# A change to a kernel

A Trainium2 kernel in raw Bass. Each change is traced through the code before it is run; then its result is given, and at the end why.

## The kernel

This version passes the check below. Parts that the changes do not touch are left out, as marked.

~~~python
import numpy as np
import concourse.bass as bass
from concourse import mybir
from contextlib import ExitStack
F32 = mybir.dt.float32
F16 = mybir.dt.float16
I32 = mybir.dt.int32
U32 = mybir.dt.uint32
ALU = mybir.AluOpType
ACT = mybir.ActivationFunctionType
AX = mybir.AxisListType
P = 128
NB, NTOK, D = 8, 256, 192
NT = NB * NTOK // P
ROWS = NB * NTOK
D1 = D - P
EMB, GP, CH = 64, 16, 3
HD = 16
NH, NH0 = D // HD, P // HD
HW = HD + 1
ND0 = NH0 * HW
NDW = NH * HW
QW = 2 * P
NE, TOPK, HID = 16, 4, 384
QT = ROWS // P
# ... lines 26 to 37 stand in the diff
SQ = 2.0 ** 9
LN_EPS, RMS_EPS, ATT_EPS = 1e-5, 1e-5, 1e-6
LIMIT, ALPHA = 7.0, 1.702
# ... lines 41 to 70 stand in the diff
        WA = sb("WA", [P, 2 * (QW + 2 * D) + 2 * D])
# ... lines 72 to 74 left out
        GW = sb("GW", [P, 2, NE])
# ... lines 76 to 82 stand in the diff
        mark = [0]
        def carve(shape, dt=F32, parts=P):
            n = 1
            for k in shape:
                n *= k
            words = n if dt != F16 else n // 2
            a = mark[0]
            mark[0] += words
            assert mark[0] <= RW, mark[0]
            v = R[0:parts, a:a + words]
            if dt != F32:
                v = v.bitcast(dt)
            if len(shape) == 1:
                return v
            names = "abcde"[:len(shape)]
            return v.rearrange("p (" + " ".join(names) + ") -> p " + " ".join(names),
                               **{names[k]: shape[k] for k in range(len(shape))})
# ... lines 100 to 134 left out
            return G1w, raw_c15, raw_d15
# ... lines 136 to 142 stand in the diff
        tail = mark[0]
        hnT = carve([2, 3, 256], F16)
        ek, rk, phk = carve([2, D]), carve([2, D]), carve([2, 2, D])
        vx = carve([2, 2, NDW])
# ... lines 147 to 179 stand in the diff
        bank = [pairs[(k + 1) // 2 % 4][:, (k + 1) % 2, :] for k in range(8)]
# ... lines 181 to 187 left out
        s_aw = sem("s_attention_weights_loaded")
        s_raw = [sem(f"s_expert_loaded{e}") for e in range(NE)]
        s_dup = sem("s_high_tails_doubled")
# ... lines 191 to 193 left out
        s_ms = sem("s_constants_set")
        s_h = sem("s_h_matmul"); s_he = sem("s_h_copied")
        s_dv = sem("s_vector_chain")
        s_hn = sem("s_hn"); s_hh = sem("s_hn_high"); s_hr = sem("s_hn_rows"); s_hnt = sem("s_hn_transposed"); s_hnte = sem("s_hnT_copied")
        s_kv = sem("s_kv"); s_q = sem("s_q"); s_ke = sem("s_k_parts"); s_qe = sem("s_q_parts")
        s_phk = sem("s_phi_k"); s_phq = sem("s_phi_q")
# ... lines 200 to 216 stand in the diff
        s_fin = sem("s_final")
        block = ctx.enter_context(nc.Block())
        def wait(eng, s, v):
# ... lines 220 to 225 stand in the diff
            sp.dma_start(C32[:, :], c32).then_inc(s_c, 16)
            sp.dma_start(C16[:, :], c16).then_inc(s_c, 16)
            sp.dma_start(srow_raw[:, :], sraw).then_inc(s_c, 16)
# ... lines 229 to 238 left out
            sp.dma_start(GB[:, :], gb).then_inc(s_aw, 16)
            sp.dma_start(WO[:, 0, :], wo[0:P, :]).then_inc(s_aw, 16)
            sp.dma_start(WO[0:D1 + 1, 1, :], wo[P:D + 1, :]).then_inc(s_aw, 16)
            load_expert(NE - 3)
            load_expert(NE - 2)
# ... lines 244 to 292 stand in the diff
            po.wait_ge(s_z, 1)
            po.memset(CT1[D1:D1 + 1, :], 1.0).then_inc(s_ms, 1)
            po.wait_ge(s_ms, 1)
            po.wait_ge(s_idx, 16)
            def take(dst, src, col, s):
                po.indirect_dma_start(out=dst, out_offset=None, in_=src,
                                      in_offset=bass.IndirectOffsetOnAxis(ap=idx_sb[:, col:col + 1], axis=0)).then_inc(s, 16)
# ... lines 300 to 303 left out
            for k in range(2):
# ... lines 305 to 360 stand in the diff
            po.wait_ge(s_fin, 16)
        chain = {}
        def link(eng, ins):
            chain["n"] = chain.get("n", 0) + 1
            ins.then_inc(s_dv, 1)
            eng.wait_ge(s_dv, chain["n"])
        @block.vector
        def _(ve):
# ... lines 369 to 430 left out
            ve.scalar_tensor_tensor(out=GS16[0:D1, 3, :], in0=GS[0:D1, 1, :], scalar=SQ, in1=GS16[0:D1, 2, :],
                                    op0=ALU.mult, op1=ALU.subtract).then_inc(s_al, 1)
# ... lines 433 to 435 left out
            copy_x0(1)
# ... lines 437 to 449 stand in the diff
                    ve.wait_ge(s_he, t // 2 + 1)
                    ins = ve.bn_stats(bst[:, t, :], h_all[:, t, :])
                link(ve, ins)
                for t in range(t0, t1):
# ... lines 454 to 460 stand in the diff
                for j in range(2):
# ... lines 462 to 500 left out
            def second_statistics(b):
# ... lines 502 to 507 left out
                ve.wait_ge(s_h2, b + 1)
# ... lines 509 to 514 stand in the diff
                wait(ve, s_th, b)
                for j in range(2):
                    ins = ve.tensor_scalar(tp[:, j, :], h_all[:, 2 * b + j, :], mv2[:, 2 * b + j, 0:1],
                                           rr[:, p, 1, j:j + 1], ALU.subtract, ALU.mult)
# ... lines 519 to 525 stand in the diff
                ve.wait_ge(s_ga, b + 1)
                ve.scalar_tensor_tensor(out=g_all[:, 2 * b:2 * b + 2, :],
                                        in0=bank[7][:, 384:416].rearrange("p (t e) -> p t e", t=2), scalar=1.0 / SQ,
                                        in1=GB[:, :].rearrange("p (t e) -> p t e", t=1).broadcast_to([P, 2, NE]),
                                        op0=ALU.mult, op1=ALU.add).then_inc(s_gc, 1)
            full = [P, 2, TOPK, NE]
            def choose(b):
# ... lines 533 to 543 left out
                link(ve, ve.tensor_tensor(oh[:, p], iota16.rearrange("p (a k e) -> p a k e", a=1, k=1).broadcast_to(full),
                                          ixf[:, :, :].rearrange("p t (k e) -> p t k e", e=1).broadcast_to(full), ALU.is_equal))
# ... lines 546 to 551 stand in the diff
                link(ve, ve.tensor_reduce(es[:, :], ew[:, p, :, :], AX.X, ALU.add))
                link(ve, ve.reciprocal(es[:, :], es[:, :]))
                link(ve, ve.scalar_tensor_tensor(out=ew[:, p, :, :], in0=ew[:, p, :, :], scalar=1.0 / (SA * S2),
                                                 in1=es[:, :].rearrange("p (t k) -> p t k", k=1).broadcast_to([P, 2, TOPK]),
# ... lines 556 to 602 stand in the diff
                if s + 2 < NB:
# ... lines 604 to 609 left out
                divide(s)
# ... lines 611 to 617 stand in the diff
                if s >= 2:
# ... lines 619 to 622 left out
                    choose(s - 2)
# ... lines 624 to 651 stand in the diff
            link(ve, ve.tensor_tensor_scan(cnt[:, 2, :], ones16[:, 0:NE], cnt[:, 1, :], 0.0, ALU.mult, ALU.add))
# ... lines 653 to 673 stand in the diff
# ... lines 674 to 697 left out
        def _(ac):
# ... lines 699 to 746 left out
            ac.activation(GS16[:, 2, :], GS[:, 1, :], ACT.Copy, scale=SQ).then_inc(s_ah, 1)
            high(13)
            high(14)
# ... lines 750 to 762 stand in the diff
                wait(ac, s_hnt, b - 1)
                ac.activation(hr[:, p, :, 0:D], hn, ACT.Copy).then_inc(s_hh, 1)
# ... lines 765 to 785 left out
            def copy_attT(b):
                ac.wait_ge(s_att_t, b + 1)
                wait(ac, s_o, b)
                ac.activation(attT[:, 0, :], bank[6][:, 0:256], ACT.Copy)
                ac.activation(attT[0:D1, 1, :], bank[6][0:D1, 256:512], ACT.Copy).then_inc(s_att, 1)
# ... lines 791 to 799 stand in the diff
                wait(ac, s_ga, b - 1)
                ac.activation(tpT[:, p, :, :].rearrange("p c n -> p (c n)"), tptb, ACT.Copy).then_inc(s_tpte, 1)
            def base(b):
# ... lines 803 to 806 left out
                ins.then_inc(s_base, 1)
# ... lines 808 to 824 stand in the diff
# ... lines 825 to 830 left out
# ... lines 831 to 852 stand in the diff
                ac.wait_ge(s_tr, t + 1)
                ac.activation(Ct[:, p, :, :], trs[p][:, 0:384].rearrange("p (c t) -> p c t", c=3), ACT.Copy)
                ac.activation(Cb[0:D1, p, :], trs[p][0:D1, 128:256], ACT.Copy).then_inc(s_tc, 1)
            def sigmoid(t):
                p = t % 2
                ac.wait_ge(s_l1, t + 1)
                ac.activation(sg[:, p, :], bank[1 + 2 * p][:, 0:HID], ACT.Sigmoid, scale=ALPHA / S1).then_inc(s_sg, 1)
            def high_half(t):
                p = t % 2
# ... lines 862 to 868 stand in the diff
                ac.activation(yv[:, t % 4, :], bank[5][:, 0:D], ACT.Copy,
                              scale=Gr32[:, t % RING, bass.ds(e + D, 1)]).then_inc(s_y, 1)
# ... lines 871 to 880 left out
        def _(pe):
# ... lines 882 to 915 left out
            for k in range(2):
                pe.wait_ge(s_by, 3 + k)
                for q in range(2):
# ... lines 919 to 925 left out
# ... lines 926 to 932 stand in the diff
                for j in range(2):
                    t = slice(P * (2 * b + j), P * (2 * b + j + 1))
                    o = bank[4 + b % 4][:, D * j:D * (j + 1)]
# ... lines 936 to 945 stand in the diff
                wait(pe, s_hnte, b)
# ... lines 947 to 951 left out
            def tp_transposes(b):
                p = b % 2
                pe.wait_ge(s_row, b + 1)
                wait(pe, s_gc, b)
# ... lines 956 to 962 stand in the diff
                pe.wait_ge(s_hnte, b + 1)
                wait(pe, s_ke, b)
# ... lines 965 to 985 left out
            def state(b):
# ... lines 987 to 993 stand in the diff
                    mm(a, phk[:, p, j, 0:P], vx[:, p, j, 0:ND0], start=False, stop=j == 1)
# ... lines 995 to 1039 left out
            def keep_busy(n):
                for _ in range(n):
                    mm(bank[1], ident16, W2s[:, 0, 0, 0:512], start=True, stop=True)
            def ranks(b):
# ... lines 1044 to 1051 left out
                mm(o[:, NE:2 * NE], ones16, Mx[:, 2 * b, :], start=False, stop=True).then_inc(s_rp, 1)
# ... lines 1053 to 1073 stand in the diff
# ... lines 1074 to 1077 left out
                    tp_transposes(s - 2)
# ... lines 1079 to 1086 stand in the diff
                if s >= 2:
# ... lines 1088 to 1091 left out
            project(NB - 1)
# ... lines 1093 to 1120 stand in the diff
                pe.wait_ge(s_gr[t % RING], 16 * (t // RING + 1))
                wait(pe, s_tc, t - 1)
                for c in range(3):
# ... lines 1124 to 1130 stand in the diff
                e = experts[t]
                pe.wait_ge(s_tc, t + 1)
                wait(pe, s_u, t - 1)
# ... lines 1134 to 1172 left out
def kernel(x, L0_tok_W0, L0_tok_b0, L0_tok_W1, L0_tok_b1, L0_tok_W2, L0_tok_b2, L0_tok_Wf, L0_tok_bf,
# ... lines 1174 to 1185 left out
# ... lines 1186 to 1192 stand in the diff
# ... lines 1193 to 1208 left out
    sraw = _np.stack([ns[0:P], _np.concatenate([tail, one[0, D1:]]),
# ... lines 1210 to 1232 stand in the diff
    m1c = _np.concatenate([m1[:, P:D], b1[:, None], b1[:, None], pat, b2r, b2r], axis=1)
# ... lines 1234 to 1242 left out
    p1 = _np.tile(interpolation(64), (2, 1))
    m16 = interpolation(16)
# ... lines 1245 to 1254 stand in the diff
           for k, v in arrays.items()}
# ... lines 1256 to 1259 left out
~~~

## The check

Each version is built for the chip and then run in the instruction-level simulator with its race detector on. The run must end, and the outputs must be finite and agree with the reference within bounds. A version can fail by a data race, a semaphore race, a deadlock, NaN or inf, wrong values, a read of memory that it has not written, or a refusal by the build. The simulator fills memory that was never written with NaN and refuses most reads of bytes that still belong to an earlier tile. The race detector takes semaphore waits and drains, with what follows from them, as order. Queue order serves between TensorE's matmuls and transposes, except in the row-tile case below; on another engine it does not order a compute instruction's write after an earlier compute instruction's read, whatever the distance. It also counts as data races, when nothing orders them, two engines on one PSUM bank and 32-partition quadrant, reads included; two matmuls from different row tiles of one tiling mode into one bank and quadrant; and two Pool instructions in which different Q7 cores both read or both write the same 16 partitions, the cores being counted from each operand's start partition. A wait on an engine's compute instruction covers its earlier compute instructions. Most reads of SBUF or PSUM bytes last written under another tensor's name are refused, padding included.

## Change 1, to the kernel above

~~~diff
--- before.py
+++ after.py
@@ -26,12 +26,11 @@
 TILES = ROWS * TOPK // P + NE - 1
 STEPS = TILES
 RING = 8
-AHEAD = 6
-TAB = STEPS + 1
 ROWC = D1 + 5
-CAP = 2048
+CAP = ROWS + P
 HC = HID // P
-ROWT = D + D + 2 * NE
+ROWW = D + NE + 1
+BUFS = 4
 S1 = 2.0 ** 9
 S2 = 2.0 ** 9
 SA = 2.0 ** 9
@@ -41,30 +40,29 @@
 SIGMAX = float(1.0 / (1.0 + np.exp(-np.float64(LIMIT * ALPHA))))
 MAGIC = 1597463007.0
 def build(nc, x0, x1, x2, idx, w0t, w1t, w2t, wft, bcol, wqk, wo, gw, gb, m1a, m1c, m2, sraw,
-          c32, c16, p1, p2, out):
+          c32, c16, p1, p2, pads, out):
     with ExitStack() as ctx:
         def sb(name, shape, dt=F32):
             return ctx.enter_context(nc.sbuf_tensor(name, shape, dt))
         def sem(name):
             return ctx.enter_context(nc.semaphore(name))
-        t_dram = nc.dram_tensor("t_dram", [ROWS + P, ROWT // 2], F32, kind="Internal").ap()
+        xs = nc.dram_tensor("xs", [NE * CAP + P, ROWW], F32, kind="Internal").ap()
         acc_odd = nc.dram_tensor("acc_odd", [ROWS + P, D], F32, kind="Internal").ap()
         W1s = sb("W1s", [P, NE, 4, 2 * HID], F16)
         W2s = sb("W2s", [P, NE, 2, HC * D], F16)
-        C32 = sb("C32", [P, 128 + ND0 + 16 + 2 + NT + NE + 1])
-        C16 = sb("C16", [P, 128 * 3 + 256 + ND0 + 2 * NE + P], F16)
+        C32 = sb("C32", [P, 128 + ND0 + 16 + 2 + NE])
+        C16 = sb("C16", [P, 128 * 3 + ND0 + 2 * NE + P], F16)
         srow_raw = sb("srow_raw", [P, 4])
         srow = sb("srow", [P, 3])
         ident, bmask = C32[:, 0:128], C32[:, 128:128 + ND0]
         c0 = 128 + ND0
-        iota16, pcol, pcol_pad, idv = (C32[:, c0:c0 + NE], C32[:, c0 + 16:c0 + 17], C32[:, c0 + 17:c0 + 18],
-                                       C32[:, c0 + 18:c0 + 18 + NT])
-        emask, jcol = C32[:, c0 + 18 + NT:c0 + 18 + NT + NE], C32[:, c0 + 18 + NT + NE:c0 + 19 + NT + NE]
-        ident16, ustrict, ones16, iota256 = C16[:, 0:128], C16[:, 128:256], C16[:, 256:384], C16[:, 384:640]
-        den16 = C16[:, 640:640 + ND0]
-        base16 = C16[:, 640 + ND0:640 + ND0 + 2 * NE]
-        bcol16 = C16[0:ROWC, 640 + ND0 + 2 * NE:640 + ND0 + 2 * NE + P]
-        idx_sb = sb("idx_sb", [P, 42], I32)
+        iota16, pcol, offcol, capb = (C32[:, c0:c0 + NE], C32[:, c0 + 16:c0 + 17], C32[:, c0 + 17:c0 + 18],
+                                      C32[:, c0 + 18:c0 + 18 + NE])
+        ident16, ustrict, ones16 = C16[:, 0:128], C16[:, 128:256], C16[:, 256:384]
+        den16 = C16[:, 384:384 + ND0]
+        base16 = C16[:, 384 + ND0:384 + ND0 + 2 * NE]
+        bcol16 = C16[0:ROWC, 384 + ND0 + 2 * NE:384 + ND0 + 2 * NE + P]
+        idx_sb = sb("idx_sb", [P, 42 + NT], I32)
         WF0 = sb("WF0", [P, D])
         WF1 = sb("WF1", [D1 + 1, D])
         BC = sb("BC", [P, 2])
@@ -76,7 +74,7 @@
         GS = sb("GS", [P, 2, NE])
         GS16 = sb("GS16", [P, 4, NE], F16)
         GB = sb("GB", [P, NE])
-        lz = sb("lz", [P, 208])
+        lz = sb("lz", [P, D])
         h_all = sb("h_all", [P, NT, D])
         RW = 11136
         R = sb("R", [P, RW])
@@ -136,7 +134,7 @@
         mark[0] = 0
         bst, mv, mv2 = carve([NT, 6]), carve([NT, 2]), carve([NT, 2])
         rs1, ve1 = carve([NT]), carve([NT])
-        nw = carve([3, NT])
+        nw = carve([NT])
         vv, rr = carve([2, 2, 2]), carve([2, 2, 2])
         nw2 = carve([2, 3, 4])
         hn, hr = carve([2, D]), carve([2, 2, 2 * D], F16)
@@ -147,33 +145,29 @@
         eq, rq, phq = carve([2 * 256]), carve([2 * 256]), carve([2, 256])
         kvm = carve([NDW])
         assert mark[0] <= RW - 2 * ROWS
-        rows32 = carve([2, 2, D])
-        rows = rows32.rearrange("p s t n -> p (s t n)").bitcast(F16).rearrange("p (s t n) -> p s t n", s=2, t=2)
+        rowb = carve([BUFS, 2, ROWW])
+        rows = rowb.rearrange("p s t n -> p (s t n)").bitcast(F16).rearrange("p (s t n) -> p s t n", s=BUFS, t=2)
         att, zz = carve([2, D]), carve([2, 2 * NH])
         attT = carve([2, 256])
         tp = carve([2, D])
-        tpT = carve([2, 3, 256], F16)
         g_all = carve([NT, NE])
-        Boh = WA[:, 0:1024].bitcast(F16).rearrange("p (n c) -> p n c", n=8)
+        tpT = WA[:, 0:768].bitcast(F16).rearrange("p (s c n) -> p s c n", s=2, c=3)
         oh = WA[:, 1024:1280].rearrange("p (s t k e) -> p s t k e", s=2, t=2, k=TOPK)
-        Aoh = carve([8, P], F16)
         mx8, ix8 = carve([2, 8]), carve([2, 8], U32)
         ixf, ew, es = carve([2, TOPK]), carve([2, 2, TOPK]), carve([2])
-        ohw, combs = carve([2, TOPK, NE]), carve([2, 2, NE])
+        ohw = carve([2, TOPK, NE])
         Mx, Mall = carve([NT, NE], F16), carve([NB, NE], F16)
-        sl_i, sl, slf = carve([3, 8], I32), carve([2, 8], F16), carve([8])
-        Lsum = carve([2 * P])
+        sl_i = carve([BUFS, 8], I32)
         mark[0] = tail
-        cnt_i, cnt, tt_e = carve([NE], I32), carve([5, NE]), carve([4])
-        Sel, lpad, LiT = carve([2, TAB], F16), carve([TAB]), carve([2 * P], F16)
+        cnt_i, cnt, tt_e = carve([NE], I32), carve([6, NE]), carve([6])
         mark[0] = 4 * D
         Ct, Cb = carve([2, 3, P], F16), carve([2, P], F16, parts=67)
         sg, lin, uu, av = (carve([2, HID]) for _ in range(4))
         ah, al = carve([2, HID], F16), carve([2, HID], F16)
         yv = carve([4, D])
-        Li = sb("Li", [P, TAB], I32)
-        tab = sb("tab", [1, P], I32)
-        Grw = carve([RING * ROWT // 2])
+        tab = sb("tab", [1, 2, P], I32)
+        prow = sb("prow", [1, NE], I32)
+        Grw = carve([RING * ROWW])
         Gr = Grw.bitcast(F16).rearrange("p (s n) -> p s n", s=RING)
         Gr32 = Grw.rearrange("p (s n) -> p s n", s=RING)
         pairs = [ctx.enter_context(nc.psum_tensor(f"pair{k}", [P, 2, 512], F32)) for k in range(4)]
@@ -200,17 +194,17 @@
         s_stt = sem("s_state"); s_kvm = sem("s_state_masked"); s_nd = sem("s_num_den"); s_atr = sem("s_att_rows"); s_att_t = sem("s_att_transposed")
         s_att = sem("s_attT_copied"); s_o = sem("s_attention_out"); s_h2 = sem("s_h2")
         s_tp = sem("s_tp"); s_th = sem("s_high_rows"); s_tpt = sem("s_tp_transposed"); s_tpte = sem("s_tpT_copied")
-        s_ga = sem("s_gate"); s_row = sem("s_rows_ready"); s_rowd = [sem(f"s_rows_stored{k}") for k in range(2)]
+        s_ga = sem("s_gate"); s_row = sem("s_rows_ready")
         s_z = sem("s_zero_rows"); s_zd = sem("s_zeros_stored")
-        s_mv = sem("s_second_statistics"); s_rr = sem("s_second_roots"); s_po = sem("s_gpsimd_chain")
+        s_mv = sem("s_second_statistics"); s_rr = sem("s_second_roots")
         s_gs = sem("s_gate_weights_scaled"); s_gc = sem("s_gates_copied"); s_ah = sem("s_attention_weights_high"); s_al = sem("s_attention_weights_low")
-        s_nx = sem("s_top_negated"); s_ex = sem("s_top_exp"); s_cb = sem("s_comb_ready"); s_cbd = [sem(f"s_comb_stored{k}") for k in range(2)]
+        s_nx = sem("s_top_negated"); s_ex = sem("s_top_exp"); s_cb = sem("s_comb_ready")
         s_mr = sem("s_members"); s_ma = sem("s_members_summed"); s_rp = sem("s_rank"); s_ru = sem("s_rank_used"); s_sl = sem("s_slots")
-        s_oha = sem("s_onehot_tile"); s_ohs = sem("s_onehot_scaled"); s_ohb = sem("s_onehot_row"); s_ohu = sem("s_onehot_used")
-        s_sel = sem("s_selection"); s_la = sem("s_list_added"); s_li = sem("s_list_selected")
+        s_idr = sem("s_row_numbers"); s_sct = [sem(f"s_rows_scattered{k}") for k in range(BUFS)]
+        s_cn = sem("s_counts"); s_pr = sem("s_pad_starts"); s_pad = sem("s_pads_stored")
         s_base = sem("s_base"); s_based = sem("s_base_stored")
         s_tabt = sem("s_table_columns"); s_tabp = sem("s_table_row"); s_tab = sem("s_table_ready")
-        s_gr = [sem(f"s_tile_gathered{k}") for k in range(RING)]
+        s_gr = [sem(f"s_tile_loaded{k}") for k in range(RING)]
         s_tr = sem("s_tile_transposed"); s_tc = sem("s_tile_copied"); s_l1 = sem("s_hidden"); s_sg = sem("s_sigmoid")
         s_lin = sem("s_linear_clipped"); s_u = sem("s_gated"); s_a = sem("s_a"); s_at = sem("s_a_transposed"); s_ahi = sem("s_a_high"); s_alo = sem("s_a_low")
         s_l2 = sem("s_y"); s_y = sem("s_y_weighted"); s_sc = [sem(f"s_scattered{k}") for k in range(2)]
@@ -220,6 +214,11 @@
             if v > 0:
                 eng.wait_ge(s, v)
         NCONST = 3 * 16
+        def store_pads(eng, experts):
+            eng.wait_ge(s_pr, 1)
+            for e in experts:
+                a = eng.value_load(prow[0:1, e:e + 1], min_val=0, max_val=NE * CAP - P)
+                eng.dma_start(xs[bass.ds(a, P), :], pads).then_inc(s_pad, 16)
         @block.sync
         def _(sp):
             sp.dma_start(idx_sb[:, :], idx).then_inc(s_idx, 16)
@@ -244,49 +243,27 @@
             sp.wait_ge(s_by, 2)
             sp.wait_ge(s_x, 6)
             load_expert(NE - 1)
+            sp.wait_ge(s_lo, NE)
+            sp.dma_start(W1s[D1:P, :, 2, :], W1s[0:D1, :, 2, :]).then_inc(s_dup, 16)
             sp.wait_ge(s_z, 1)
             for t in range(NT + 1):
-                sp.dma_start(acc_odd[t * P:(t + 1) * P, :], lz[:, 0:D]).then_inc(s_zd, 16)
-            sp.dma_start(out[ROWS:ROWS + P, :], lz[:, 0:D]).then_inc(s_zd, 16)
-            sp.dma_start(t_dram[ROWS:ROWS + P, :], lz[:, 0:ROWT // 2]).then_inc(s_zd, 16)
-            sp.wait_ge(s_lo, NE)
-            sp.dma_start(W1s[D1:P, :, 2, :], W1s[0:D1, :, 2, :]).then_inc(s_dup, 16)
-            tv = t_dram[0:ROWS, :].rearrange("(t p) n -> p t n", p=P)
+                sp.dma_start(acc_odd[t * P:(t + 1) * P, :], lz[:, :]).then_inc(s_zd, 16)
+            sp.dma_start(out[ROWS:ROWS + P, :], lz[:, :]).then_inc(s_zd, 16)
+            sp.dma_start(xs[NE * CAP:NE * CAP + P, :], pads).then_inc(s_pad, 16)
             ov = out[0:ROWS, :].rearrange("(t p) n -> p t n", p=P)
-            for b in range(NB + 1):
-                if b < NB:
-                    sp.wait_ge(s_row, b + 1)
-                    sp.dma_start(tv[:, 2 * b:2 * b + 2, 0:D], rows32[:, b % 2, :, :]).then_inc(s_rowd[b % 2], 16)
-                    sp.wait_ge(s_base, b + 1)
-                    sp.dma_start(ov[:, 2 * b:2 * b + 2, :], h_all[:, 2 * b:2 * b + 2, :]).then_inc(s_based, 16)
-                if b >= 1:
-                    c = b - 1
-                    sp.wait_ge(s_cb, c + 1)
-                    sp.dma_start(tv[:, 2 * c:2 * c + 2, D:D + NE], combs[:, c % 2, :, :]).then_inc(s_cbd[c % 2], 16)
-        def roots(eng, b, then):
-            p = b % 2
-            var, mean = mv2[:, 2 * b:2 * b + 2, 1], mv2[:, 2 * b:2 * b + 2, 0]
-            f = "p a t -> p (a t)"
-            y, v = rr[:, p, :, :].rearrange(f), vv[:, p, :, :].rearrange(f)
-            s0, s1, s2 = nw2[:, p, 0, :], nw2[:, p, 1, :], nw2[:, p, 2, :]
-            then(eng.tensor_scalar(vv[:, p, 0, :], var, LN_EPS, None, ALU.add))
-            then(eng.tensor_scalar(s0[:, 0:2], vv[:, p, 0, :], RMS_EPS, None, ALU.mult))
-            then(eng.tensor_tensor(vv[:, p, 1, :], s0[:, 0:2], var, ALU.add))
-            then(eng.tensor_scalar(y.bitcast(I32), v.bitcast(I32), -0.5, MAGIC, ALU.mult, ALU.add))
-            for _ in range(3):
-                then(eng.tensor_tensor(s0, y, y, ALU.mult))
-                then(eng.tensor_tensor(s1, s0, v, ALU.mult))
-                then(eng.tensor_scalar(s2, s1, -0.5, 1.5, ALU.mult, ALU.add))
-                then(eng.tensor_tensor(y, y, s2, ALU.mult))
-            then(eng.tensor_tensor(s0[:, 0:2], mean, rr[:, p, 0, :], ALU.mult))
-            eng.tensor_scalar(s1[:, 0:2], s0[:, 0:2], -1.0, None, ALU.mult)
-            eng.tensor_scalar(s2[:, 0:2], rr[:, p, 0, :], 1.0, None, ALU.add).then_inc(s_rr, 1)
-        def onehot_row(eng, b):
-            eng.wait_ge(s_sl, b + 1)
-            wait(eng, s_ohu, b)
-            for n in range(8):
-                ins = eng.tensor_scalar(Boh[:, n, :], iota256, slf[:, n:n + 1], None, ALU.is_equal)
-            ins.then_inc(s_ohb, 1)
+            for b in range(NB):
+                sp.wait_ge(s_base, b + 1)
+                sp.dma_start(ov[:, 2 * b:2 * b + 2, :], h_all[:, 2 * b:2 * b + 2, :]).then_inc(s_based, 16)
+            store_pads(sp, range(0, NE // 2))
+            sp.wait_ge(s_tab, 1)
+            sp.wait_ge(s_pad, 16 * (NE + 1))
+            for k in range(BUFS):
+                sp.wait_ge(s_sct[k], 16 * 8 * NB // BUFS)
+            for t in range(STEPS):
+                off = sp.value_load(tab[0:1, 1, t:t + 1], min_val=0, max_val=NE * CAP)
+                if t >= RING:
+                    sp.wait_ge(s_sc[t % 2], 16 * ((t - RING) // 2 + 1))
+                sp.dma_start(Gr32[:, t % RING, :], xs[bass.ds(off, P), :]).then_inc(s_gr[t % RING], 16)
         @block.gpsimd
         def _(po):
             po.memset(lz[:, :], 0.0).then_inc(s_z, 1)
@@ -305,56 +282,37 @@
                 for j in range(16):
                     q = 16 * k + j
                     take(G0w[:, 24 * q:24 * (q + 1)], x0, q, s_g0[k])
-            po.wait_ge(s_he, NB)
+            po.wait_ge(s_h, 1)
+            po.wait_ge(s_lo, NE)
             po.memset(vx[:, :, :, :], 1.0).then_inc(s_ms, 1)
             po.wait_ge(s_ms, 2)
+            po.wait_ge(s_h, NB)
             po.memset(attT[D1:D1 + 1, 1, :], 1.0).then_inc(s_ms, 1)
             po.wait_ge(s_ms, 3)
             po.memset(Mall[:, 0, :], 0.0).then_inc(s_ma, 1)
-            def members(b):
-                po.wait_ge(s_mr, b + 1)
-                po.wait_ge(s_ma, 2 * b + 1)
-                po.tensor_tensor(Mall[:, b + 1, :], Mall[:, b, :], Mx[:, 2 * b, :], ALU.add).then_inc(s_ma, 1)
-                po.wait_ge(s_ma, 2 * b + 2)
-                po.tensor_tensor(Mall[:, b + 1, :], Mall[:, b + 1, :], Mx[:, 2 * b + 1, :], ALU.add).then_inc(s_ma, 1)
-            links = [0]
-            def then(ins):
-                links[0] += 1
-                ins.then_inc(s_po, 1)
-                po.wait_ge(s_po, links[0])
-            for s in range(1, NB + 1):
-                b = s - 1
-                po.wait_ge(s_mv, b + 1)
-                wait(po, s_row, b - 1)
-                wait(po, s_base, b - 1)
-                roots(po, b, then)
-                if s >= 3:
-                    members(s - 3)
-                    onehot_row(po, s - 3)
-            members(NB - 2)
-            onehot_row(po, NB - 2)
+            for b in range(NB):
+                q = b % BUFS
+                po.wait_ge(s_sl, b + 1)
+                po.tensor_copy(rowb[:, q, :, D + NE:D + NE + 1].bitcast(I32),
+                               idx_sb[:, 42 + 2 * b:42 + 2 * b + 2].rearrange("p (t n) -> p t n", n=1)).then_inc(s_idr, 1)
+                po.wait_ge(s_idr, b + 1)
+                for j in range(2):
+                    for k in range(TOPK):
+                        n = TOPK * j + k
+                        po.indirect_dma_start(out=xs, out_offset=bass.IndirectOffsetOnAxis(ap=sl_i[:, q, n:n + 1], axis=0),
+                                              in_=rowb[:, q, j, :], in_offset=None).then_inc(s_sct[q], 16)
             po.wait_ge(s_tab, 1)
-            po.wait_ge(s_rowd[0], 16 * NB // 2)
-            po.wait_ge(s_rowd[1], 16 * NB // 2)
-            po.wait_ge(s_cbd[0], 16 * NB // 2)
-            po.wait_ge(s_cbd[1], 16 * NB // 2)
-            po.wait_ge(s_zd, 16 * (NT + 3))
-            def gather(t):
-                po.indirect_dma_start(out=Gr32[:, t % RING, :], out_offset=None, in_=t_dram,
-                                      in_offset=bass.IndirectOffsetOnAxis(ap=Li[:, t:t + 1], axis=0)).then_inc(s_gr[t % RING], 16)
-            for t in range(AHEAD):
-                gather(t)
-                if t == 0:
-                    po.memset(Cb[D1:67, :, :], 1.0).then_inc(s_ms, 1)
+            for k in range(BUFS):
+                po.wait_ge(s_sct[k], 16 * 8 * NB // BUFS)
+            po.memset(Cb[D1:67, :, :], 1.0).then_inc(s_ms, 1)
+            po.wait_ge(s_zd, 16 * (NT + 2))
             po.wait_ge(s_based, 16 * NB)
             for t in range(STEPS):
                 po.wait_ge(s_y, t + 1)
                 wait(po, s_sc[t % 2], 16 * (t // 2))
-                po.indirect_dma_start(out=(out, acc_odd)[t % 2],
-                                      out_offset=bass.IndirectOffsetOnAxis(ap=Li[:, t:t + 1], axis=0),
+                li = Gr32[:, t % RING, D + NE:D + NE + 1].bitcast(I32)
+                po.indirect_dma_start(out=(out, acc_odd)[t % 2], out_offset=bass.IndirectOffsetOnAxis(ap=li, axis=0),
                                       in_=yv[:, t % 4, :], in_offset=None, compute_op=ALU.add).then_inc(s_sc[t % 2], 16)
-                if t + AHEAD < STEPS:
-                    gather(t + AHEAD)
             for k in range(2):
                 po.wait_ge(s_sc[k], 16 * ((STEPS + 1 - k) // 2))
             po.dma_start(out[0:ROWS, :], acc_odd[0:ROWS, :], accum_op=ALU.add, max_dma_last_dim=4096).then_inc(s_fin, 16)
@@ -437,13 +395,12 @@
             copy_level0(1)
             low(15)
             ve.wait_ge(s_lo, NE)
-            def rsqrt(y, v, s0, s1, s2):
+            def rsqrt(y, v, s0):
                 link(ve, ve.tensor_scalar(y.bitcast(I32), v.bitcast(I32), -0.5, MAGIC, ALU.mult, ALU.add))
                 for _ in range(3):
-                    link(ve, ve.tensor_tensor(s0, y, y, ALU.mult))
-                    link(ve, ve.tensor_tensor(s1, s0, v, ALU.mult))
-                    link(ve, ve.tensor_scalar(s2, s1, -0.5, 1.5, ALU.mult, ALU.add))
-                    link(ve, ve.tensor_tensor(y, y, s2, ALU.mult))
+                    link(ve, ve.scalar_tensor_tensor(out=s0, in0=y, scalar=-0.5, in1=v, op0=ALU.mult, op1=ALU.mult))
+                    link(ve, ve.tensor_tensor(s0, s0, y, ALU.mult))
+                    link(ve, ve.scalar_tensor_tensor(out=y, in0=s0, scalar=1.5, in1=y, op0=ALU.add, op1=ALU.mult))
             def first_statistics(b0, b1):
                 t0, t1 = 2 * b0, 2 * b1
                 for t in range(t0, t1):
@@ -454,7 +411,7 @@
                     ins = ve.bn_aggr(mv[:, t, :], bst[:, t, :])
                 link(ve, ins)
                 link(ve, ve.tensor_scalar(ve1[:, t0:t1], mv[:, t0:t1, 1], LN_EPS, None, ALU.add))
-                rsqrt(rs1[:, t0:t1], ve1[:, t0:t1], nw[:, 0, t0:t1], nw[:, 1, t0:t1], nw[:, 2, t0:t1])
+                rsqrt(rs1[:, t0:t1], ve1[:, t0:t1], nw[:, t0:t1])
             def normalise(b):
                 p = b % 2
                 wait(ve, s_hr, b)
@@ -509,6 +466,21 @@
                 for j in range(2):
                     ins = ve.bn_aggr(mv2[:, 2 * b + j, :], bst[:, 2 * b + j, :])
                 ins.then_inc(s_mv, 1)
+            def roots(b):
+                p = b % 2
+                var, mean = mv2[:, 2 * b:2 * b + 2, 1], mv2[:, 2 * b:2 * b + 2, 0]
+                f = "p a t -> p (a t)"
+                y, v = rr[:, p, :, :].rearrange(f), vv[:, p, :, :].rearrange(f)
+                s0, s1, s2 = nw2[:, p, 0, :], nw2[:, p, 1, :], nw2[:, p, 2, :]
+                ve.wait_ge(s_mv, b + 1)
+                wait(ve, s_base, b - 1)
+                link(ve, ve.tensor_scalar(vv[:, p, 0, :], var, LN_EPS, None, ALU.add))
+                link(ve, ve.scalar_tensor_tensor(out=vv[:, p, 1, :], in0=vv[:, p, 0, :], scalar=RMS_EPS, in1=var,
+                                                 op0=ALU.mult, op1=ALU.add))
+                rsqrt(y, v, s0)
+                ve.scalar_tensor_tensor(out=s1[:, 0:2], in0=mean, scalar=-1.0, in1=rr[:, p, 0, :],
+                                        op0=ALU.mult, op1=ALU.mult)
+                ve.tensor_scalar(s2[:, 0:2], rr[:, p, 0, :], 1.0, None, ALU.add).then_inc(s_rr, 1)
             def second_norm(b):
                 p = b % 2
                 ve.wait_ge(s_rr, b + 1)
@@ -519,7 +491,7 @@
                 ins.then_inc(s_tp, 1)
             def low_rows(b):
                 ve.wait_ge(s_th, b + 1)
-                r2 = rows[:, b % 2, :, :]
+                r2 = rows[:, b % BUFS, :, :]
                 ve.tensor_tensor(r2[:, :, D:D + D1], tp[:, :, P:D], r2[:, :, P:D], ALU.subtract)
                 ve.tensor_tensor(r2[:, :, D + D1:2 * D], tp[:, :, 0:P], r2[:, :, 0:P], ALU.subtract).then_inc(s_row, 1)
             def gates(b):
@@ -546,6 +518,12 @@
                 with nc.allow_low_precision(reason="sums of zeros and one one are exact"):
                     ve.tensor_reduce(Mx[:, 2 * b:2 * b + 2, :], oh[:, p].rearrange("p t k e -> p t e k"), AX.X,
                                      ALU.add).then_inc(s_mr, 1)
+                if b < NB - 1:
+                    ve.wait_ge(s_mr, b + 1)
+                    ve.wait_ge(s_ma, 2 * b + 1)
+                    ve.tensor_tensor(Mall[:, b + 1, :], Mall[:, b, :], Mx[:, 2 * b, :], ALU.add).then_inc(s_ma, 1)
+                    ve.wait_ge(s_ma, 2 * b + 2)
+                    ve.tensor_tensor(Mall[:, b + 1, :], Mall[:, b + 1, :], Mx[:, 2 * b + 1, :], ALU.add).then_inc(s_ma, 1)
             def weights(b):
                 p = b % 2
                 ve.wait_ge(s_ex, b + 1)
@@ -556,47 +534,25 @@
                                                  op0=ALU.mult, op1=ALU.mult))
                 link(ve, ve.tensor_tensor(ohw[:, :, :, :], oh[:, p],
                                           ew[:, p, :, :].rearrange("p t (k e) -> p t k e", e=1).broadcast_to(full), ALU.mult))
-                wait(ve, s_cbd[p], 16 * (b // 2))
-                ve.tensor_reduce(combs[:, p, :, :], ohw[:, :, :, :].rearrange("p t k e -> p t e k"), AX.X,
+                ve.tensor_reduce(rowb[:, b % BUFS, :, D:D + NE], ohw[:, :, :, :].rearrange("p t k e -> p t e k"), AX.X,
                                  ALU.add).then_inc(s_cb, 1)
                 ve.wait_ge(s_cb, b + 1)
-            def add_list(b):
-                ve.wait_ge(s_ohu, b + 1)
-                part = bank[4][:, 256:512]
-                if b == 0:
-                    ve.tensor_copy(Lsum, part).then_inc(s_la, 1)
-                elif b < NB - 1:
-                    ve.wait_ge(s_la, b)
-                    ve.tensor_tensor(Lsum, Lsum, part, ALU.add).then_inc(s_la, 1)
-                else:
-                    ve.wait_ge(s_la, b)
-                    ve.tensor_tensor(LiT, Lsum, part, ALU.add).then_inc(s_la, 1)
             def slots(b):
                 p = b % 2
                 ve.wait_ge(s_rp, b + 1)
                 ranks = bank[5][:, 416:416 + 2 * NE].rearrange("p (t k e) -> p t k e", t=2, k=1).broadcast_to(full)
                 ve.tensor_tensor(ohw[:, :, :, :], oh[:, p], ranks, ALU.mult).then_inc(s_ru, 1)
                 ve.wait_ge(s_ru, b + 1)
-                with nc.allow_low_precision(reason="whole numbers below 32768"):
-                    link(ve, ve.tensor_reduce(sl_i[:, 0, :].rearrange("p (t k) -> p t k", t=2), ohw[:, :, :, :], AX.X, ALU.add))
-                ve.tensor_single_scalar(sl_i[:, 1, :], sl_i[:, 0, :], 8, ALU.logical_shift_right)
-                link(ve, ve.tensor_single_scalar(sl_i[:, 2, :], sl_i[:, 0, :], 255, ALU.bitwise_and))
-                wait(ve, s_ohb, b)
-                ve.tensor_copy(slf, sl_i[:, 2, :])
-                ve.tensor_copy(sl[:, :, :], sl_i[:, 1:3, :]).then_inc(s_sl, 1)
-            def onehot_tile(b):
+                with nc.allow_low_precision(reason="whole numbers below 65536"):
+                    ve.tensor_reduce(sl_i[:, b % BUFS, :].rearrange("p (t k) -> p t k", t=2), ohw[:, :, :, :], AX.X,
+                                     ALU.add).then_inc(s_sl, 1)
                 ve.wait_ge(s_sl, b + 1)
-                if b >= 1:
-                    add_list(b - 1)
-                ve.tensor_tensor(Aoh[:, :, :], iota256[:, 0:P].rearrange("p (n c) -> p n c", n=1).broadcast_to([P, 8, P]),
-                                 sl[:, 0, :].rearrange("p (n c) -> p n c", c=1).broadcast_to([P, 8, P]),
-                                 ALU.is_equal).then_inc(s_oha, 1)
             first_statistics(0, 2)
             normalise(0)
             low_normal(0)
             normalise(1)
             low_normal(1)
-            first_statistics(2, NB)
+            first_statistics(2, 4)
             phi_k(0)
             phi_q(0)
             for s in range(NB):
@@ -611,7 +567,10 @@
                 if s >= 3:
                     weights(s - 3)
                     slots(s - 3)
-                    onehot_tile(s - 3)
+                if s >= 1:
+                    roots(s - 1)
+                if s == 0:
+                    first_statistics(4, NB)
                 if s + 1 < NB:
                     phi_k(s + 1)
                     phi_q(s + 1)
@@ -624,28 +583,23 @@
                 if s >= 1:
                     low_rows(s - 1)
             second_statistics(NB - 1)
+            roots(NB - 1)
             choose(NB - 3)
+            second_norm(NB - 1)
             weights(NB - 3)
             slots(NB - 3)
-            onehot_tile(NB - 3)
-            second_norm(NB - 1)
+            low_rows(NB - 1)
             gates(NB - 2)
-            low_rows(NB - 1)
             choose(NB - 2)
             weights(NB - 2)
             slots(NB - 2)
             gates(NB - 1)
             choose(NB - 1)
-            onehot_tile(NB - 2)
+            ve.wait_ge(s_cn, 1)
+            ve.tensor_tensor(prow[:, :], bank[3][0:1, 0:NE], capb[0:1, :], ALU.add).then_inc(s_pr, 1)
             weights(NB - 1)
             slots(NB - 1)
-            onehot_tile(NB - 1)
-            wait(ve, s_ohu, NB - 1)
-            ve.tensor_tensor(Boh[:, :, :], iota256.rearrange("p (n c) -> p n c", n=1).broadcast_to([P, 8, 256]),
-                             sl[:, 1, :].rearrange("p (n c) -> p n c", c=1).broadcast_to([P, 8, 256]),
-                             ALU.is_equal).then_inc(s_ohb, 1)
-            ve.wait_ge(s_rp, NB)
-            link(ve, ve.tensor_scalar(cnt[:, 0, :], bank[5][:, 448:448 + NE], 127.0, None, ALU.add))
+            link(ve, ve.tensor_scalar(cnt[:, 0, :], bank[3][:, 0:NE], 127.0, None, ALU.add))
             link(ve, ve.tensor_copy(cnt_i, cnt[:, 0, :]))
             link(ve, ve.tensor_single_scalar(cnt_i, cnt_i, 7, ALU.logical_shift_right))
             link(ve, ve.tensor_copy(cnt[:, 1, :], cnt_i))
@@ -653,21 +607,17 @@
             ve.tensor_scalar(cnt[:, 4, :], cnt[:, 2, :], pcol, None, ALU.is_le)
             link(ve, ve.tensor_tensor(cnt[:, 3, :], cnt[:, 2, :], cnt[:, 1, :], ALU.subtract))
             ve.tensor_reduce(tt_e[:, 0:1], cnt[:, 4, :], AX.X, ALU.add)
-            link(ve, ve.tensor_tensor(cnt[:, 0, :], cnt[:, 3, :], emask, ALU.mult))
-            ve.tensor_scalar(tt_e[:, 1:2], tt_e[:, 0:1], float(NE - 1), None, ALU.min).then_inc(s_tabt, 1)
-            link(ve, ve.tensor_reduce(tt_e[:, 2:3], cnt[:, 0, :], AX.X, ALU.add))
-            link(ve, ve.tensor_tensor(tt_e[:, 2:3], tt_e[:, 2:3], jcol, ALU.add))
-            link(ve, ve.tensor_scalar(tt_e[:, 3:4], tt_e[:, 2:3], 1.0, None, ALU.add))
-            for k in range(2):
-                ins = ve.tensor_scalar(Sel[:, k, :], iota256[:, 0:TAB], tt_e[:, 2 + k:3 + k], None, ALU.is_equal)
-            ins.then_inc(s_sel, 1)
+            link(ve, ve.scalar_tensor_tensor(out=cnt[:, 5, :], in0=cnt[:, 3, :], scalar=float(-P), in1=capb,
+                                             op0=ALU.mult, op1=ALU.add))
+            ve.tensor_scalar(cnt[:, 0, :], iota16, tt_e[:, 0:1], None, ALU.is_equal)
+            ve.tensor_scalar(tt_e[:, 1:2], tt_e[:, 0:1], float(NE - 1), None, ALU.min)
+            link(ve, ve.tensor_scalar(tt_e[:, 4:5], tt_e[:, 0:1], float(NE), None, ALU.is_lt))
+            link(ve, ve.tensor_tensor(cnt[:, 0, :], cnt[:, 0, :], cnt[:, 5, :], ALU.mult))
+            link(ve, ve.tensor_reduce(tt_e[:, 3:4], cnt[:, 0, :], AX.X, ALU.add))
+            link(ve, ve.tensor_scalar(tt_e[:, 3:4], tt_e[:, 3:4], offcol, None, ALU.add))
+            ve.tensor_scalar(tt_e[:, 2:3], tt_e[:, 3:4], tt_e[:, 4:5], float(NE * CAP), ALU.mult, ALU.add).then_inc(s_tabt, 1)
             ve.wait_ge(s_tabp, 1)
-            ve.tensor_copy(tab[:, :], bank[2][0:1, 0:P])
-            add_list(NB - 1)
-            ve.wait_ge(s_li, 1)
-            link(ve, ve.tensor_scalar(lpad, bank[3][:, 0:TAB], 0.0, pcol_pad, ALU.is_equal, ALU.mult))
-            ve.scalar_tensor_tensor(out=Li[:, :], in0=bank[3][:, 0:TAB], scalar=-1.0, in1=lpad,
-                                    op0=ALU.add, op1=ALU.add).then_inc(s_tab, 1)
+            ve.tensor_copy(tab.rearrange("p a t -> p (a t)"), bank[2][0:1, 0:2 * P]).then_inc(s_tab, 1)
             def gated(t):
                 p = t % 2
                 ve.wait_ge(s_l1, t + 1)
@@ -750,13 +700,12 @@
             high(15)
             copy_x0(1)
             copy_level0(1)
-            for b in range(NB):
+            def copy_h(b):
                 ac.wait_ge(s_h, b + 1)
                 if b == 2:
                     ac.wait_ge(s_lo, NE - 1)
                 ac.activation(h_all[:, 2 * b:2 * b + 2, :], bank[4 + b % 4][:, 0:2 * D].rearrange("p (t n) -> p t n", t=2),
                               ACT.Copy).then_inc(s_he, 1)
-            ac.wait_ge(s_ms, 3)
             def high_normal(b):
                 p = b % 2
                 ac.wait_ge(s_hn, b + 1)
@@ -791,9 +740,8 @@
             def high_rows(b):
                 p = b % 2
                 ac.wait_ge(s_tp, b + 1)
-                wait(ac, s_rowd[p], 16 * (b // 2))
-                wait(ac, s_tpt, b - 1)
-                ac.activation(rows[:, p, :, 0:D], tp, ACT.Copy).then_inc(s_th, 1)
+                wait(ac, s_sct[b % BUFS], 16 * 8 * (b // BUFS))
+                ac.activation(rows[:, b % BUFS, :, 0:D], tp, ACT.Copy).then_inc(s_th, 1)
             def copy_tpT(b):
                 p = b % 2
                 ac.wait_ge(s_tpt, b + 1)
@@ -808,17 +756,17 @@
             def exp_top(b):
                 ac.wait_ge(s_nx, b + 1)
                 ac.activation(ew[:, b % 2, :, :], ew[:, b % 2, :, :], ACT.Exp).then_inc(s_ex, 1)
-            def scale_onehot(b):
-                ac.wait_ge(s_oha, b + 1)
-                for j in range(2):
-                    a = Aoh[:, TOPK * j:TOPK * (j + 1), :]
-                    ins = ac.activation(a, a, ACT.Copy, scale=idv[:, 2 * b + j:2 * b + j + 1])
-                ins.then_inc(s_ohs, 1)
+            for b in range(6):
+                copy_h(b)
             high_normal(0)
+            copy_h(6)
             high_normal(1)
+            copy_h(7)
             copy_hnT(0)
+            ac.wait_ge(s_ms, 2)
             kv_parts(0)
             q_parts(0)
+            ac.wait_ge(s_ms, 3)
             for s in range(NB):
                 if s + 2 < NB:
                     high_normal(s + 2)
@@ -831,22 +779,18 @@
                 if s + 1 < NB:
                     kv_parts(s + 1)
                     q_parts(s + 1)
-                if s >= 3:
-                    scale_onehot(s - 3)
                 copy_attT(s)
                 if s >= 1:
                     high_rows(s - 1)
                     base(s - 1)
             copy_tpT(NB - 2)
             exp_top(NB - 3)
-            scale_onehot(NB - 3)
             high_rows(NB - 1)
             base(NB - 1)
             copy_tpT(NB - 1)
             exp_top(NB - 2)
             exp_top(NB - 1)
-            scale_onehot(NB - 2)
-            scale_onehot(NB - 1)
+            store_pads(ac, range(NE // 2, NE))
             ac.wait_ge(s_ms, 4)
             def copy_tile(t):
                 p = t % 2
@@ -862,7 +806,7 @@
                 ac.wait_ge(s_at, t + 1)
                 ac.activation(ah[:, p, :], bank[6][:, 0:HID], ACT.Copy, scale=SA / (S1 * S1)).then_inc(s_ahi, 1)
             def weighted(t):
-                e = ac.value_load(tab[0:1, t:t + 1], min_val=0, max_val=NE - 1)
+                e = ac.value_load(tab[0:1, 0, t:t + 1], min_val=0, max_val=NE - 1)
                 ac.wait_ge(s_l2, t + 1)
                 if t >= 4:
                     ac.wait_ge(s_sc[t % 2], 16 * ((t - 4) // 2 + 1))
@@ -926,7 +870,7 @@
                     mm(l0bank[q][0:EMB, :], W0T, X0T[:, q, :], start=True, stop=True).then_inc(s_x, 1)
             pe.wait_ge(s_xe, 10)
             pe.wait_ge(s_xa, 8)
-            for b in range(NB):
+            def embed(b):
                 wait(pe, s_he, b - 3)
                 if b == 3:
                     pe.wait_ge(s_xa, 12)
@@ -936,10 +880,6 @@
                     mm(o, CT0[:, t], WF0[:, :], start=True, stop=False)
                     ins = mm(o, CT1[:, t], WF1[:, :], start=False, stop=True)
                 ins.then_inc(s_h, 1)
-            pe.wait_ge(s_aw, 16 * 5)
-            pe.wait_ge(s_al, 1)
-            pe.wait_ge(s_he, NB)
-            pe.wait_ge(s_ms, 3)
             def hn_transposes(b):
                 p = b % 2
                 pe.wait_ge(s_hr, b + 1)
@@ -956,7 +896,7 @@
                 for j in range(2):
                     for c in range(3):
                         ins = pe.transpose(tptb[:, 256 * c + P * j:256 * c + P * (j + 1)],
-                                           rows[:, p, j, P * c:P * (c + 1)], ident16)
+                                           rows[:, b % BUFS, j, P * c:P * (c + 1)], ident16)
                 ins.then_inc(s_tpt, 1)
             def kv(b):
                 p = b % 2
@@ -987,7 +927,6 @@
                 p = b % 2
                 pe.wait_ge(s_phk, b + 1)
                 wait(pe, s_kvm, b)
-                wait(pe, s_la, b - 4)
                 a, c = bank[4][:, 0:ND0], bank[4][0:D1, ND0:NDW]
                 mm(a, ones16[0:1, :], den16[0:1, :], start=True, stop=False)
                 for j in range(2):
@@ -1053,21 +992,21 @@
             def counts():
                 pe.wait_ge(s_mr, NB)
                 pe.wait_ge(s_ma, 2 * NB - 1)
-                pe.wait_ge(s_ru, NB - 1)
-                o = bank[5][:, 448:448 + NE]
+                pe.wait_ge(s_qe, NB)
+                o = bank[3][:, 0:NE]
                 mm(o, ones16, Mall[:, NB - 1, :], start=True, stop=False)
                 mm(o, ones16, Mx[:, NT - 2, :], start=False, stop=False)
-                mm(o, ones16, Mx[:, NT - 1, :], start=False, stop=True)
-            def onehots(b):
-                pe.wait_ge(s_ohs, b + 1)
-                pe.wait_ge(s_ohb, b + 1)
-                wait(pe, s_la, b)
-                for n in range(8):
-                    ins = mm(bank[4][:, 256:512], Aoh[:, n, :], Boh[:, n, :], start=n == 0, stop=n == 7)
-                ins.then_inc(s_ohu, 1)
+                mm(o, ones16, Mx[:, NT - 1, :], start=False, stop=True).then_inc(s_cn, 1)
+            for b in range(6):
+                embed(b)
             hn_transposes(0)
+            embed(6)
+            embed(7)
+            pe.wait_ge(s_aw, 16 * 5)
+            pe.wait_ge(s_al, 1)
             kv(0)
             query(0)
+            pe.wait_ge(s_he, NB)
             for s in range(NB):
                 state(s)
                 if s >= 1:
@@ -1079,8 +1018,6 @@
                 if s >= 3:
                     ranks(s - 3)
                 num_den(s)
-                if s >= 4:
-                    onehots(s - 4)
                 if s + 1 < NB:
                     kv(s + 1)
                     query(s + 1)
@@ -1093,28 +1030,20 @@
             tp_transposes(NB - 2)
             ranks(NB - 3)
             gate(NB - 2)
-            onehots(NB - 4)
-            keep_busy(12)
+            keep_busy(16)
             tp_transposes(NB - 1)
             keep_busy(4)
             ranks(NB - 2)
             gate(NB - 1)
-            onehots(NB - 3)
-            keep_busy(8)
+            keep_busy(12)
             counts()
             ranks(NB - 1)
-            onehots(NB - 2)
             keep_busy(8)
-            onehots(NB - 1)
-            keep_busy(6)
             pe.wait_ge(s_tabt, 1)
-            mm(bank[2][0:1, 0:P], tt_e[:, 1:2], ident, start=True, stop=True).then_inc(s_tabp, 1)
-            pe.wait_ge(s_la, NB)
-            pe.wait_ge(s_sel, 1)
             for k in range(2):
-                ins = mm(bank[3][:, 0:TAB], LiT[:, P * k:P * (k + 1)], Sel[:, k, :], start=k == 0, stop=k == 1)
-            ins.then_inc(s_li, 1)
-            keep_busy(16)
+                ins = mm(bank[2][0:1, P * k:P * (k + 1)], tt_e[:, 1 + k:2 + k], ident, start=True, stop=True)
+            ins.then_inc(s_tabp, 1)
+            keep_busy(40)
             pe.wait_ge(s_dup, 16)
             pe.wait_ge(s_tab, 1)
             def tile_transposes(t):
@@ -1124,7 +1053,7 @@
                     ins = pe.transpose(trs[t % 2][:, P * c:P * (c + 1)], Gr[:, t % RING, P * c:P * (c + 1)], ident16)
                 ins.then_inc(s_tr, 1)
             def expert(t):
-                return bass.ds(pe.value_load(tab[0:1, t:t + 1], min_val=0, max_val=NE - 1), 1)
+                return bass.ds(pe.value_load(tab[0:1, 0, t:t + 1], min_val=0, max_val=NE - 1), 1)
             experts = {}
             def hidden(t):
                 p = t % 2
@@ -1186,7 +1115,8 @@
     i0 = A(L0_tok_idx0).reshape(2, 128, 16).transpose(1, 0, 2).reshape(128, 32)
     i1 = A(L0_tok_idx1).reshape(64, 2, 8).transpose(1, 0, 2).reshape(128, 8)
     i2 = A(L0_tok_idx2).reshape(16, 8, 2).transpose(1, 0, 2).reshape(128, 2)
-    idx = _np.concatenate([i0, i1, i2], axis=1)
+    ids = _np.arange(ROWS, dtype=i0.dtype).reshape(NT, P).T
+    idx = _np.concatenate([i0, i1, i2, ids], axis=1)
     wft = _np.concatenate([A(L0_tok_Wf).T, A(L0_tok_bf)[None]], axis=0)
     b0, b1_, b2_ = A(L0_tok_b0), A(L0_tok_b1), A(L0_tok_b2)
     bcol = _np.stack([_np.concatenate([b0, b1_]), _np.concatenate([b2_, b2_])], axis=1)
@@ -1210,23 +1140,20 @@
                       _np.concatenate([tail, one[1, D1:]]), _np.concatenate([tail, tail])], axis=1)
     r = _np.arange(P)
     c0 = 128 + ND0
-    c32 = _np.zeros((P, c0 + 19 + NT + NE), f32)
+    c32 = _np.zeros((P, c0 + 18 + NE), f32)
     c32[:, 0:128] = _np.eye(P)
     c32[:, 128:c0] = (r[:, None] // HD) == (_np.arange(ND0)[None, :] // HW)
     c32[:, c0:c0 + NE] = _np.arange(NE)
     c32[:, c0 + 16] = r
-    c32[:, c0 + 17] = ROWS + 1 + r
-    c32[:, c0 + 18:c0 + 18 + NT] = r[:, None] + P * _np.arange(NT) + 1
-    c32[:, c0 + 18 + NT:c0 + 18 + NT + NE] = (r[:, None] // 8) == _np.arange(NE)[None, :]
-    c32[:, c0 + 18 + NT + NE] = 2 * (r % 8)
-    c16 = _np.zeros((P, 640 + ND0 + 2 * NE + P), _np.float16)
+    c32[:, c0 + 17] = P * r - NE * CAP
+    c32[:, c0 + 18:c0 + 18 + NE] = CAP * _np.arange(NE)
+    c16 = _np.zeros((P, 384 + ND0 + 2 * NE + P), _np.float16)
     c16[:, 0:128] = _np.eye(P)
     c16[:, 128:256] = r[:, None] < r[None, :]
     c16[:, 256:384] = 1
-    c16[:, 384:640] = _np.arange(256)
-    c16[:, 640:640 + ND0] = _np.arange(ND0) % HW == HD
-    c16[:, 640 + ND0:640 + ND0 + 2 * NE] = CAP * (_np.arange(2 * NE) % NE)
-    c16[D1 + 3:ROWC, 640 + ND0 + 2 * NE:] = SA
+    c16[:, 384:384 + ND0] = _np.arange(ND0) % HW == HD
+    c16[:, 384 + ND0:384 + ND0 + 2 * NE] = CAP * (_np.arange(2 * NE) % NE)
+    c16[D1 + 3:ROWC, 384 + ND0 + 2 * NE:] = SA
     pat = _np.zeros((NE, 1, 2 * HID), f32)
     pat[:, 0, HID:] = 1
     b2r = _np.concatenate([A(L0_ffn_mlp2_b), _np.zeros((NE, 2 * HID - D), f32)], axis=1)[:, None]
@@ -1245,10 +1172,12 @@
     p2 = _np.zeros((P, 512), f32)
     for q in range(8):
         p2[16 * q:16 * q + 16, 256 * (q % 2):256 * (q % 2) + 256] = m16
+    pads = _np.zeros((P, ROWW), f32)
+    pads[:, D + NE] = (ROWS + r).astype(_np.int32).view(f32)
     arrays = {"x0": x0, "x1": x1, "x2": x2, "idx": idx, "w0t": A(L0_tok_W0).T, "w1t": A(L0_tok_W1).T,
               "w2t": A(L0_tok_W2).T, "wft": wft, "bcol": bcol, "wqk": wqk, "wo": wo,
               "gw": gw, "gb": gb, "m1a": m1[:, 0:P], "m1c": m1c, "m2": m2,
-              "sraw": sraw, "c32": c32, "c16": c16, "p1": p1, "p2": p2}
+              "sraw": sraw, "c32": c32, "c16": c16, "p1": p1, "p2": p2, "pads": pads}
     arrays = {k: _np.ascontiguousarray(v) for k, v in arrays.items()}
     nc = _bacc.Bacc("TRN2", target_bir_lowering=False, num_devices=1)
     aps = {k: nc.dram_tensor(f"in_{k}", v.shape, _mybir.dt.from_np(v.dtype), kind="ExternalInput").ap()
~~~

### Trace

1. Hunks in order.
- Constants: `CAP` goes from 2048 to `ROWS + P` = 2176; `ROWW` = 209; `BUFS` = 4; `AHEAD`, `TAB`, `ROWT` go.
- `t_dram` is replaced by `xs` [16*2176+128, 209]; `C32` and `C16` shrink; `capb`, `offcol` are new; `idx_sb` gains 16 columns; `lz` is [P,192].
- Carves: `nw` shrinks; `rowb` [4,2,209] replaces `rows32`; `tpT` moves to `WA[:, 0:768]`; `sl_i` [4,8]; `tab` [1,2,P]; `prow`; `Grw` 8*209 words.
- Semaphores: `s_idr`, `s_sct[4]`, `s_cn`, `s_pr`, `s_pad` are new; `s_rowd`, `s_cbd`, `s_po` and the one-hot ones go.
- SP: `store_pads`, pad store, dynamic tile loads from `xs`.
- Pool: memset waits change; indirect scatter of `rowb` into `xs`; `li` read from `Gr32`.
- VectorE: new `rsqrt`, `roots`, `Mall` sums in `choose`, `slots` writes `sl_i`, `prow`, new table arithmetic, reordered tail.
- ScalarE: `copy_h`, `high_rows` waits, `store_pads`.
- TensorE: `embed` interleaved with `hn_transposes(0)`, `counts` into `bank[3]`, two table matmuls into `bank[2]`.
- Host: `ids`, `c32`, `c16`, `pads`.

2. Are the expert bases exact in fp16? `base16` holds `CAP * e` = 2176e = 17e * 128. For e = 15, 17e = 255 needs 8 bits and 32640 is under 65504. Exact. The rank lines that use it are left out.

3. Space in `R`. The pre-loop region gains `rowb` 1672 words against `rows32` 768, and loses `tpT` 768, `Aoh` 512, `Lsum` 256, `combs` 64: a net fall. The tile region: 768 + 384 + 128 + 1536 + 384 + 384 + 768 = 4352, plus `Grw` 1672 = 6024, under 11136. Both fit.

4. Does `tpT` in `WA[:, 0:768]` overwrite weights still in use? `WA` has 2*(256+384)+384 = 1664 words. `Boh` used words 0:1024 late in the loop; `tpT` is first written at `copy_tpT(0)`, after `s_tpt` ≥ 1, which follows TensorE's `s_al` wait. `s_al` is raised by the VectorE instruction after the low-half weight work, which follows VectorE's wait for ScalarE's `s_ah`. The `kv`/`query` operands are left out, so whether they read `WA` is not shown. `oh` at 1024:1280 does not overlap.

5. Reuse of `rowb` slot q = b % 4. Writers: `high_rows` (ScalarE), `low_rows`, `weights` (VectorE), the id copy (Pool). Readers: eight scatters, `tp_transposes` and `low_rows`. `high_rows(4)` waits `s_sct[0]` ≥ 128, all eight scatters of b = 0. Those followed `s_sl` ≥ 1, which follows `weights(0)`, `choose(0)`, `gates(0)` with its `s_ga` wait, hence `tp_transposes(0)`. So the removed `s_tpt` wait is covered. `low_rows(4)` waits `s_th` ≥ 5; `weights(4)` comes later on VectorE; Pool's copy for b = 4 waits `s_sl` ≥ 5. The scatter reads: `s_sl` covers earlier VectorE writes, `s_th` covers ScalarE's, `s_idr` the id copy. `sl_i[:, 0]` rewritten at `slots(4)` lies behind the same `s_th` chain. All four writers are ordered.

6. Deadlock on that wait? `high_rows(4)` runs at s = 5; `slots(0)` runs at s = 3. In the tail `high_rows(7)` needs `slots(3)`, done at s = 6. `s_sct[q]` values: waits at 128 and 256 (= 16*8*8/4). The second batch on slot q is issued only after `s_sl` ≥ q+5, itself behind the 128 wait, so 128 can only be met by the first batch. The counts agree.

7. Moved `roots`. `rr[:, p]` was guarded by `s_row` b-1 and `s_base` b-1. On VectorE, `roots(b)` waits `s_mv` ≥ b+1, an increment on a later VectorE instruction, which covers `second_norm(b-2)`. `s_base` is kept. The Newton step is y*(1.5 − 0.5*v*y*y), unchanged in value. The last two instructions read `rr` after the final link. Closed. `first_statistics(4, NB)` at s = 0 precedes `normalise(4)` at s = 2.

8. Does `hn_transposes(0)` between `embed(5)` and `embed(6)` collide in PSUM? `embed(b)` writes `bank[4 + b % 4]` after `s_he` ≥ b−3. Its target bank is defined in left-out lines; ScalarE's order `copy_h(0..5)`, `high_normal(0)`, `copy_h(6)` matches TensorE's, so no cycle: `embed(6)` needs `s_he` ≥ 3. `pe.wait_ge(s_ms, 3)` is gone; `project` reads `attT` behind `s_att`, and ScalarE waits `s_ms` ≥ 3 before the loop. `state` reads `vx` behind `s_phk`, which follows `kv_parts(0)` behind `s_ms` ≥ 2, through left-out waits.

9. Earlier Pool memsets. `vx` now waits `s_h` ≥ 1 and `s_lo` ≥ 16 instead of `s_he` ≥ 8. The assert `mark[0] <= RW - 2 * ROWS` keeps `vx` below the top region; the earlier carves aliasing it are left out. `attT` waits `s_h` ≥ 8, the last read of `CT0`/`CT1`. No printed reader remains open.

10. `bank[3]` for `counts`. It waits `s_qe` ≥ 8; VectorE reads after `s_cn` ≥ 1. `keep_busy` writes `bank[1]`. The later `hidden(1)` write to `bank[3]` follows `s_tab`, raised after the linked `cnt` read. `prow` is I32 from an fp32 add of whole numbers: count + 2176e, at most 34688 = 16*2176 − 128, the stated `max_val`.

11. Pad stores against scatters in `xs`. Expert e's pads cover rows 2176e+cnt to +127, scatters cover 2176e to 2176e+cnt−1. The addresses are disjoint, but the scatters of b = 4 to 7 are unordered against `store_pads`, since it waits only for `s_pr` and no earlier wait on SP or ScalarE covers their completion. If indirect or dynamic DMAs count by resolved rows, there is no overlap; the Trainium skill does not say how the detector sizes them. Each (token, k) has its own slot, so scatters touch distinct rows too.

12. Tile loads. SP waits `s_tab`, `s_pad` ≥ 272 (17 stores), all `s_sct`. Offset: (2176e − 128*start + 128t − 34816)*valid + 34816; invalid tiles read the pad block at 34816. A tile ends at most at cnt+127, which is written. For t = 8 the wait is `s_sc[0]` ≥ 16, scatter 0, which read `li` from slot 0 after `weighted(0)`. For t = 78: 16*36, scatter 70. Pool issues scatter t+2 only after `s_sc` ≥ 16*(t//2+1), so each value has one source. `Grw` (words 4352–6024) aliases pre-loop buffers; `s_tab` follows TensorE's last loop work through `s_tabp`, ScalarE's `exp_top(7)` through `weights(7)`, and `base(7)` precedes it. `Cb` memset follows `s_tab`. `s_zd` = 17+1 = 18 = NT+2 stores.

13. Table chain. `cnt[:, 0]` is rewritten by `is_equal` after links cover its earlier read. `tt_e[:, 1:2]` is covered by the later `s_tabt`. The two `bank[2]` matmuls each use start on disjoint columns with no accumulation; the Trainium skill, PSUM page, states that this clears bits, not data. Pad ids 2048+r are unique within a tile and their weights are zero.

14. Weighing. No printed line yields a certain fault; every count resolves. The riskiest new accesses are the pad stores beside the last scatters into `xs`, separated only by address, and the early `vx` memset, closed by `po.wait_ge(s_h, 1)` and `po.wait_ge(s_lo, NE)`. A data race there, or at the interleaved `hn_transposes(0)` bank, is possible but not shown. The forecast is a pass.

Verdict before the run: it passes the check (chance of passing: 57 in 100).

### Result

The version passed the check. It also gave the right result on a Trainium2 chip.

## Why change 1 passed

A near version failed with a data race:

~~~text
PsumBankConflict: PSUM bank conflict (core 0): DVE READ(pair3) and the earlier PE WRITE(pair3) both use PSUM bank 6, partitions 0-31, and nothing orders them: the earlier instruction is PE instruction #655 and engine DVE is only synchronized with PE instructions through #650.
Prior Instruction I-7284 :  PE Matmult out=[dt.float32@pair3_set+432:[[1024, 128], [1, 16]]] in=[dt.float16@R_set+19628:[[22272, 128], [1, 16]], dt.float16@C16_set+256:[[680, 128], [1, 128]]] start_tensor_calc=False stop_tensor_calc=True tile_size=(128, 128) tile_position=(0, 0)  update:S[s_rank]++1
[cut]
~~~

From that version to this one:

~~~diff
--- before.py
+++ after.py
@@ -597,8 +597,8 @@
             choose(NB - 1)
             ve.wait_ge(s_cn, 1)
-            ve.tensor_tensor(prow[:, :], bank[5][0:1, 448:448 + NE], capb[0:1, :], ALU.add).then_inc(s_pr, 1)
+            ve.tensor_tensor(prow[:, :], bank[3][0:1, 0:NE], capb[0:1, :], ALU.add).then_inc(s_pr, 1)
             weights(NB - 1)
             slots(NB - 1)
-            link(ve, ve.tensor_scalar(cnt[:, 0, :], bank[5][:, 448:448 + NE], 127.0, None, ALU.add))
+            link(ve, ve.tensor_scalar(cnt[:, 0, :], bank[3][:, 0:NE], 127.0, None, ALU.add))
             link(ve, ve.tensor_copy(cnt_i, cnt[:, 0, :]))
             link(ve, ve.tensor_single_scalar(cnt_i, cnt_i, 7, ALU.logical_shift_right))
@@ -993,6 +993,6 @@
                 pe.wait_ge(s_mr, NB)
                 pe.wait_ge(s_ma, 2 * NB - 1)
-                pe.wait_ge(s_ru, NB - 1)
-                o = bank[5][:, 448:448 + NE]
+                pe.wait_ge(s_qe, NB)
+                o = bank[3][:, 0:NE]
                 mm(o, ones16, Mall[:, NB - 1, :], start=True, stop=False)
                 mm(o, ones16, Mx[:, NT - 2, :], start=False, stop=False)
~~~

The tightest place is the new early read of the counts: `prow` is computed from the PSUM counts right after `ve.wait_ge(s_cn, 1)`, while TensorE goes from `counts()` straight into `ranks(NB - 1)`. In the near version the counts sat in `bank[5][:, 448:448 + NE]`, the bank that the rank matmul also writes: the message names a write at `pair3_set+432`, 16 columns, that raises `s_rank`. `bank[5]` is `pairs[3][:, 0, :]`, since (5+1)//2 % 4 = 3 and (5+1) % 2 = 0. The unordered VectorE read on partitions 0-31 is the `prow` line, which reads partition 0: the other read that the repair moves, into `cnt`, follows `slots(NB - 1)` and its `ve.wait_ge(s_rp, b + 1)`. `s_cn` covers the count matmuls but not the rank matmuls issued after them.

The rule comes from the message and from the Trainium skill, "PSUM — Partial Sum Buffer": two engines on one bank and quadrant collide even at disjoint columns.

This version moves the counts to `o = bank[3][:, 0:NE]`, which is `pairs[2][:, 0, :]`. The next printed writes after `counts()` go to `bank[5]`, `bank[1]` and `bank[2]`. `pe.wait_ge(s_qe, NB)` likely closes the earlier readers of `bank[3]`, whose lines are left out.

The original kernel also kept the counts in `bank[5]`; there the only read followed `ve.wait_ge(s_rp, NB)`, which covers the last rank matmul.

The trace in hindsight. Step 10 examined the right bank and found `s_qe` and `s_cn`, but it listed only `keep_busy` and `hidden(1)` as later writers. It did not test `ranks(NB - 1)` into `bank[5]`, the write that made the move necessary.

Two steps hold false numbers. Step 3 counts `sg, lin, uu, av` as 1536 words, but four carves of `[2, HID]` take 3072, so the tile region is 5888 words and 7560 with `Grw`; that is still under 11136, and its conclusion stands. Step 12 repeats the slip: `Grw` lies at words 5888–7560, not 4352–6024, which does not change its argument about order.

Steps 2, 4, 8 and 9 rested on left-out lines. Step 10 inferred the `bank[3]` write of `hidden(1)` from `sigmoid`. The result settles the doubts of steps 8, 9 and 11 for the detector: no race was reported for `hn_transposes(0)`, the early `vx` memset, or the pad stores beside the last scatters. The riskiest access named in step 14 was not the one that the near version broke.

To carry over. When a change adds or moves forward a VectorE read of a PSUM result, list the matmuls issued after the one that raises the awaited semaphore and check that each one that writes the same bank and quadrant, disjoint columns included, is either ordered after that read or covered by a wait ahead of it.
